# Two graph-network layers with node softmax and adjacency attention

A Trainium2 kernel in raw Bass, and a series of changes to it. Each change is traced through the code, then its result is given.

The kernel handles graphs in pairs, and each engine walks steps from -2 to `PAIRS + 3`, where `st.has(off)` tells whether a stage has a pair to work on in that step. Layer 0 normalises `xs`, forms q, k and v in `A`, softmaxes a node weight and writes `x1s`; layer 1 normalises `x1s`, builds masked attention in `alpha` and sums three terms, two of them propagated, in `DD`. Most PE products use a rounded part and a remainder of each operand, for example `w0_hi` and `w0_lo`. Rings of four slots hold `xs`, `adjs` and `x1s`, and each slot has its own DMA semaphore. Semaphores that count pairs or steps order the engines, while weight loads and folded constants are prepared in the peeled first steps.

## The inputs

The reference program's inputs, by name, type and shape:

~~~text
x: float32 [128, 128, 256]
adj: float32 [128, 128, 128]
L0_gnn_W_qk: float32 [128, 256]
L0_gnn_W_v: float32 [256, 256]
L1_gnn_Wv: float32 [256, 256]
L1_gnn_bv: float32 [256]
L1_gnn_aw: float32 [512, 1]
L1_gnn_ab: float32 [1]
L1_gnn_Wk: float32 [3, 256, 256]
L1_gnn_bk: float32 [3, 256]
~~~

## The kernel

This version passes the check below.

~~~python
from collections import namedtuple
from contextlib import ExitStack
import numpy as np
import concourse.bass as bass
from concourse import mybir
ALU = mybir.AluOpType
ACT = mybir.ActivationFunctionType
AX_X = mybir.AxisListType.X
F32 = mybir.dt.float32
F32R = mybir.dt.float32r
P = 128
G = 2
RING = 4
EPS = 1e-5
SLOPE = 0.2
TINY = 1e-12
class Step(namedtuple("Step", "base j pairs peeled")):
    def has(self, off):
        return not self.peeled or 0 <= self.base + self.j + off < self.pairs
    def pair(self, off):
        return self.base + (self.j + off)
    def slot(self, off):
        return (self.j + off) % RING
    def done(self, off):
        return self.base + (self.j + off + 1)
    def stepped(self, back=0):
        return self.base + (self.j + 1 - FIRST - back)
    def landed(self, off):
        return self.base * (16 // RING) + 16 * ((self.j + off) // RING + 1)
    @property
    def filling(self):
        return self.peeled and self.base + self.j < RING
    def at(self, number):
        return self.peeled and self.base + self.j == number
FIRST = -2
def over_steps(eng, pairs, step):
    last = pairs + 4
    lo, hi = 2 * RING, (pairs - 3) // RING * RING
    for s in range(FIRST, lo):
        step(Step(s // RING * RING, s % RING, pairs, True))
    with eng.Fori(lo // RING, hi // RING) as turn:
        for j in range(RING):
            step(Step(turn * RING, j, pairs, False))
    for s in range(hi, last):
        step(Step(s // RING * RING, s % RING, pairs, True))
def build(nc, x, adj2, wqk_t, wv_t, w1v_t, w1_bv, w1_aw, w1_ab, w1_wk, w1_bk, out):
    B, N, D = x.shape
    E2 = wqk_t.shape[1]
    E = E2 // 2
    K = w1_wk.shape[0]
    PAIRS = B // G
    C = D // P
    assert N == P and D == 2 * P and E2 == P and K == 3 and B % (G * RING) == 0
    QKV = E2 + D
    PS = D + 2
    SJ, SI = D, D + 1
    SCORE = 1.0 / float(E) ** 0.5
    x_pairs = x.rearrange("(p g) n d -> p n g d", g=G)
    out_pairs = out.rearrange("(p g) n d -> p n g d", g=G)
    adj_pairs = adj2.rearrange("(p g) n t m -> p n g (t m)", g=G)
    with ExitStack() as ctx:
        def sb(name, shape, dt=F32):
            return ctx.enter_context(nc.sbuf_tensor(name, shape, dt))
        def ps(name, shape):
            return ctx.enter_context(nc.psum_tensor(name, shape, F32))
        def sem(name):
            return ctx.enter_context(nc.semaphore(name))
        ident = sb("ident", [P, P])
        eps_c = sb("eps_c", [P, 2 * G])
        mhalf = sb("mhalf", [P, 2 * G])
        zero_c = sb("zero_c", [P, 2 * G])
        slope_c = sb("slope_c", [P, G])
        ones_k = sb("ones_k", [K, P])
        w0_f = sb("w0_f", [P, C, QKV])
        w2_f = sb("w2_f", [P, C, PS])
        w01_f = sb("w01_f", [P, C, 2 * D])
        w0_hi, w0_lo = sb("w0_hi", [P, C, QKV], F32R), sb("w0_lo", [P, C, QKV], F32R)
        w2_hi, w2_lo = sb("w2_hi", [P, C, PS], F32R), sb("w2_lo", [P, C, PS], F32R)
        w01_hi, w01_lo = sb("w01_hi", [P, C, 2 * D], F32R), sb("w01_lo", [P, C, 2 * D], F32R)
        wvt_f = sb("wvt_f", [P, C, D])
        aw_f = sb("aw_f", [P, C, 2])
        bv_f = sb("bv_f", [P, C])
        ab_f = sb("ab_f", [P, 1])
        bk_f = sb("bk_f", [K, D])
        bk_sum = sb("bk_sum", [P, D])
        e_const = sb("e_const", [P, 1])
        e_part, e_sum = sb("e_part", [P, 2]), sb("e_sum", [P, 1])
        xs = sb("xs", [P, RING, G, D])
        adjs = sb("adjs", [P, RING, G, 2 * N])
        x1s = sb("x1s", [P, RING, G, D])
        qkvs = sb("qkvs", [P, 2, G, QKV])
        stats = sb("stats", [P, 2, G, 6])
        carrier = sb("carrier", [P, 1])
        mv = sb("mv", [P, 2, G, 2])
        vareps, rstd = sb("vareps", [P, 2, G]), sb("rstd", [P, 2, G])
        mr, nmr = sb("mr", [P, 2, G]), sb("nmr", [P, 2, G])
        xn0, xn1 = sb("xn0", [P, G, D]), sb("xn1", [P, G, D])
        h0_hi, h0_lo = sb("h0_hi", [P, C, G, N], F32R), sb("h0_lo", [P, C, G, N], F32R)
        h1_hi, h1_lo = sb("h1_hi", [P, C, G, N], F32R), sb("h1_lo", [P, C, G, N], F32R)
        qak = sb("qak", [P, G, E])
        wcol = sb("wcol", [P, P])
        wmax, wbias = sb("wmax", [G, 1]), sb("wbias", [G, 1])
        wexp = sb("wexp", [G, N])
        wprob = sb("wprob", [P, N])
        wden, wrec = sb("wden", [G, 1]), sb("wrec", [G, 1])
        wsm = sb("wsm", [P, G])
        p2s = sb("p2s", [P, G, PS])
        p2_hi, p2_lo = sb("p2_hi", [P, G, D], F32R), sb("p2_lo", [P, G, D], F32R)
        b1, b2 = sb("b1", [P, G]), sb("b2", [P, G])
        e1, e2, emax = sb("e1", [P, G, N]), sb("e2", [P, G, N]), sb("emax", [P, G, N])
        alpha, tnat = sb("alpha", [P, G, N]), sb("tnat", [P, G, N])
        tt_hi, tt_lo = sb("tt_hi", [P, G, N], F32R), sb("tt_lo", [P, G, N], F32R)
        rsum, rsum1, rinv = sb("rsum", [P, G]), sb("rsum1", [P, G]), sb("rinv", [P, G])
        hb = sb("hb", [P, G, D])
        u_hi, u_lo = sb("u_hi", [P, G, D], F32R), sb("u_lo", [P, G, D], F32R)
        A = ps("A", [P, G, 512])
        AK = QKV
        CC = ps("CC", [P, G, 512])
        DD = ps("DD", [P, G, 512])
        T0 = ps("T0", [P, 512])
        T1 = ps("T1", [P, 512])
        T0h = T0[:, :].rearrange("p (c g n) -> p c g n", c=C, g=G)
        T1h = T1[:, :].rearrange("p (c g n) -> p c g n", c=C, g=G)
        T0t = T0[:, 0:G * N].rearrange("p (g n) -> p g n", g=G)
        x_in = [sem(f"x_in{r}") for r in range(RING)]
        adj_in = [sem(f"adj_in{r}") for r in range(RING)]
        out_done = [sem(f"out_done{r}") for r in range(RING)]
        w0_in, fold_in, w01_in, w2_in = sem("w0_in"), sem("fold_in"), sem("w01_in"), sem("w2_in")
        consts, consts2 = sem("consts"), sem("consts2")
        fold_done, e_const_ready, w_hi, w_lo = sem("fold_done"), sem("e_const_ready"), sem("w_hi"), sem("w_lo")
        w2_ready, bk_sum_ready = sem("w2_ready"), sem("bk_sum_ready")
        stats0_ready, stats1_ready, xn0_ready, xn1_ready = (
            sem("stats0_ready"), sem("stats1_ready"), sem("xn0_ready"), sem("xn1_ready"))
        mv_ready, vareps_ready, rstd_ready, mr_ready, norm_ready = (
            sem("mv_ready"), sem("vareps_ready"), sem("rstd_ready"), sem("mr_ready"), sem("norm_ready"))
        tr0_done, h0_hi_ready, h0_lo_ready = sem("tr0_done"), sem("h0_hi_ready"), sem("h0_lo_ready")
        tr1_done, h1_hi_ready, h1_lo_ready = sem("tr1_done"), sem("h1_hi_ready"), sem("h1_lo_ready")
        qkv_done, qkv_saved, adjk_done, w_ready = (sem("qkv_done"), sem("qkv_saved"), sem("adjk_done"),
                                                   sem("w_ready"))
        wt_done, wmax_ready, wbias_ready, wexp_ready = (sem("wt_done"), sem("wmax_ready"), sem("wbias_ready"),
                                                        sem("wexp_ready"))
        wrec_ready, wprob_ready, wb_done, wsm_ready, x1_ready = (
            sem("wrec_ready"), sem("wprob_ready"), sem("wb_done"), sem("wsm_ready"), sem("x1_ready"))
        p2_done, p2_saved, p2_hi_ready, p2_lo_ready = (sem("p2_done"), sem("p2_saved"), sem("p2_hi_ready"),
                                                       sem("p2_lo_ready"))
        sjt_done, b1_ready, bias_ready, exps_ready = (sem("sjt_done"), sem("b1_ready"), sem("bias_ready"),
                                                      sem("exps_ready"))
        emax_ready, alpha_ready, rsum1_ready, rinv_ready, t_ready = (
            sem("emax_ready"), sem("alpha_ready"), sem("rsum1_ready"), sem("rinv_ready"), sem("t_ready"))
        tt_done, tt_hi_ready, tt_lo_ready = sem("tt_done"), sem("tt_hi_ready"), sem("tt_lo_ready")
        u_done, u_hi_ready, u_lo_ready = sem("u_done"), sem("u_hi_ready"), sem("u_lo_ready")
        h_done = [sem(f"h_done{g}") for g in range(G)]
        hb_ready = [sem(f"hb_ready{g}") for g in range(G)]
        y_ready = sem("y_ready")
        block = ctx.enter_context(nc.Block())
        @block.sync
        def _(sp):
            def load_x(pair, slot):
                sp.dma_start(xs[:, slot], x_pairs[pair]).then_inc(x_in[slot], 16)
            def load_adj(pair, slot):
                sp.dma_start(adjs[:, slot], adj_pairs[pair]).then_inc(adj_in[slot], 16)
            load_x(0, 0)
            sp.dma_start(w0_f[:, :, 0:E2], wqk_t.rearrange("(c p) e -> p c e", p=P)).then_inc(w0_in, 16)
            sp.dma_start(w0_f[:, :, E2:QKV], wv_t.rearrange("(c p) e -> p c e", p=P)).then_inc(w0_in, 16)
            load_x(1, 1)
            load_adj(0, 0)
            sp.dma_start(wvt_f[:, :, :], w1v_t.rearrange("(c p) e -> p c e", p=P)).then_inc(fold_in, 16)
            sp.dma_start(aw_f[:, :, :], w1_aw.rearrange("(c p) t -> p c t", p=P)).then_inc(fold_in, 16)
            sp.dma_start(bv_f[:, :], w1_bv[:, :]).then_inc(fold_in, 16)
            sp.dma_start(ab_f[:, :], w1_ab.rearrange("(a o) -> a o", a=1).broadcast_to([P, 1])).then_inc(fold_in, 16)
            load_x(2, 2)
            wk_v = w1_wk.rearrange("k (c p) e -> k p c e", p=P)
            for k in range(2):
                sp.dma_start(w01_f[:, :, k * D:(k + 1) * D], wk_v[k]).then_inc(w01_in, 16)
            sp.dma_start(bk_f[:, :], w1_bk[:, :]).then_inc(fold_in, 16)
            sp.dma_start(w2_f[:, :, 0:D], wk_v[2]).then_inc(w2_in, 16)
            def step(st):
                if st.has(3) and st.has(0):
                    if st.has(-1):
                        sp.wait_ge(x1_ready, st.done(-1))
                    load_x(st.pair(3), st.slot(3))
                if st.has(-4):
                    sp.wait_ge(y_ready, st.done(-4))
                    sp.dma_start(out_pairs[st.pair(-4)], x1s[:, st.slot(-4)]).then_inc(out_done[st.slot(-4)], 16)
                if st.has(1) and st.has(0):
                    if st.has(-3):
                        sp.wait_ge(alpha_ready, st.done(-3))
                    load_adj(st.pair(1), st.slot(1))
            over_steps(sp, PAIRS, step)
            for r in range(RING):
                sp.wait_ge(out_done[r], 16 * (PAIRS // RING))
        @block.gpsimd
        def _(pool):
            pool.memset(ident[:, :], 0.0).then_inc(consts, 1)
            pool.wait_ge(consts, 1)
            pool.affine_select(out=ident[:, :], in_=ident[:, :], compare_op=ALU.not_equal, fill=1.0, base=0,
                               pattern=[[-1, P]], channel_multiplier=1).then_inc(consts, 1)
            pool.memset(eps_c[:, :], EPS).then_inc(consts, 1)
            pool.memset(mhalf[:, :], -0.5).then_inc(consts, 1)
            pool.memset(zero_c[:, :], 0.0).then_inc(consts, 1)
            pool.memset(slope_c[:, :], SLOPE).then_inc(consts, 1)
            pool.wait_ge(consts, 6)
            def step(st):
                if st.at(1):
                    pool.wait_ge(w_hi, 2)
                    pool.tensor_tensor(out=w01_lo[:, :, :], in0=w01_f[:, :, :], in1=w01_hi[:, :, :].bitcast(F32),
                                       op=ALU.subtract).then_inc(w_lo, 1)
                    pool.wait_ge(w_hi, 3)
                    pool.tensor_tensor(out=w2_lo[:, :, :], in0=w2_f[:, :, :], in1=w2_hi[:, :, :].bitcast(F32),
                                       op=ALU.subtract).then_inc(w_lo, 1)
                if st.has(2) or st.has(-2):
                    pool.wait_ge(mv_ready, st.stepped())
                    pool.tensor_tensor(out=vareps[:, :, :].rearrange("p l g -> p (l g)"),
                                       in0=mv[:, :, :, 1].rearrange("p l g -> p (l g)"),
                                       in1=eps_c[:, :], op=ALU.add).then_inc(vareps_ready, 1)
                if st.has(-3):
                    if st.at(3):
                        pool.wait_ge(e_const_ready, 3)
                    pool.wait_ge(p2_saved, st.done(-3))
                    pool.tensor_tensor(out=b1[:, :], in0=p2s[:, :, SI], in1=e_const[:, :].broadcast_to([P, G]),
                                       op=ALU.add).then_inc(b1_ready, 1)
                    pool.wait_ge(b1_ready, st.done(-3))
                    pool.tensor_tensor(out=b2[:, :], in0=b1[:, :], in1=slope_c[:, :],
                                       op=ALU.mult).then_inc(bias_ready, 1)
                if st.has(2) or st.has(-2):
                    if st.has(1):
                        pool.wait_ge(xn0_ready, st.done(1))
                    if st.has(-3):
                        pool.wait_ge(xn1_ready, st.done(-3))
                    pool.wait_ge(vareps_ready, st.stepped())
                    pool.tensor_tensor(out=rstd[:, :, :].rearrange("p l g -> p (l g)"),
                                       in0=vareps[:, :, :].rearrange("p l g -> p (l g)"),
                                       in1=mhalf[:, :], op=ALU.pow).then_inc(rstd_ready, 1)
                    pool.wait_ge(rstd_ready, st.stepped())
                    pool.tensor_tensor(out=mr[:, :, :].rearrange("p l g -> p (l g)"),
                                       in0=mv[:, :, :, 0].rearrange("p l g -> p (l g)"),
                                       in1=rstd[:, :, :].rearrange("p l g -> p (l g)"),
                                       op=ALU.mult).then_inc(mr_ready, 1)
                    pool.wait_ge(mr_ready, st.stepped())
                    pool.tensor_tensor(out=nmr[:, :, :].rearrange("p l g -> p (l g)"), in0=zero_c[:, :],
                                       in1=mr[:, :, :].rearrange("p l g -> p (l g)"),
                                       op=ALU.subtract).then_inc(norm_ready, 1)
                if st.has(-3):
                    pool.wait_ge(p2_hi_ready, st.done(-3))
                    pool.tensor_tensor(out=p2_lo[:, :, :], in0=p2s[:, :, 0:D], in1=p2_hi[:, :, :].bitcast(F32),
                                       op=ALU.subtract).then_inc(p2_lo_ready, 1)
            over_steps(pool, PAIRS, step)
        @block.scalar
        def _(act):
            def norm_x(st):
                act.wait_ge(norm_ready, st.stepped(1))
                for g in range(G):
                    last = act.activation(xn0[:, g], xs[:, st.slot(1), g], ACT.Identity,
                                          bias=nmr[:, 0, g:g + 1], scale=rstd[:, 0, g:g + 1])
                last.then_inc(xn0_ready, 1)
            def step(st):
                if st.at(FIRST):
                    act.wait_ge(w0_in, 32)
                    act.activation(w0_hi[:, :, :], w0_f[:, :, :], ACT.Copy).then_inc(w_hi, 1)
                if st.at(0):
                    act.wait_ge(w01_in, 32)
                    act.activation(w01_hi[:, :, :], w01_f[:, :, :], ACT.Copy).then_inc(w_hi, 1)
                if st.at(1):
                    act.wait_ge(w2_ready, 1)
                    act.activation(w2_hi[:, :, :], w2_f[:, :, :], ACT.Copy).then_inc(w_hi, 1)
                if st.has(-4):
                    act.wait_ge(rinv_ready, st.done(-4))
                    for g in range(G):
                        last = act.activation(tnat[:, g], alpha[:, g], ACT.Copy, scale=rinv[:, g:g + 1])
                    last.then_inc(t_ready, 1)
                if st.has(-3):
                    act.wait_ge(tr1_done, st.done(-3))
                    act.activation(h1_hi[:, :, :, :], T1h, ACT.Relu).then_inc(h1_hi_ready, 1)
                if st.has(-4):
                    act.wait_ge(tt_done, st.done(-4))
                    act.activation(tt_hi[:, :, :], T0t, ACT.Copy).then_inc(tt_hi_ready, 1)
                if st.has(-1):
                    act.wait_ge(wbias_ready, st.done(-1))
                    act.activation(wexp[:, :], CC[0:G, 1, 0:N], ACT.Exp, bias=wbias[:, :], scale=SCORE,
                                   accum_out=wden[:, :]).then_inc(wexp_ready, 1)
                if st.has(1) and st.filling:
                    norm_x(st)
                if st.has(0):
                    act.wait_ge(qkv_done, st.done(0))
                    act.activation(qkvs[:, st.j % 2], A[:, :, 0:QKV], ACT.Copy).then_inc(qkv_saved, 1)
                if st.has(-4):
                    act.wait_ge(u_done, st.done(-4))
                    act.activation(u_hi[:, :, :], DD[:, :, D:2 * D], ACT.Copy).then_inc(u_hi_ready, 1)
                if st.has(1) and not st.filling:
                    norm_x(st)
                if st.has(-3):
                    act.wait_ge(p2_done, st.done(-3))
                    if st.has(-4):
                        act.wait_ge(p2_lo_ready, st.done(-4))
                    act.activation(p2s[:, :, :], CC[:, :, 0:PS], ACT.Copy).then_inc(p2_saved, 1)
                    act.activation(p2_hi[:, :, :], CC[:, :, 0:D], ACT.Copy).then_inc(p2_hi_ready, 1)
                if st.has(-3):
                    act.wait_ge(bias_ready, st.done(-3))
                    act.wait_ge(sjt_done, st.done(-3))
                    for g in range(G):
                        act.activation(e1[:, g], A[:, g, 0:N], ACT.Exp, bias=b1[:, g:g + 1])
                        last = act.activation(e2[:, g], A[:, g, 0:N], ACT.Exp, bias=b2[:, g:g + 1], scale=SLOPE)
                    last.then_inc(exps_ready, 1)
                if st.has(1):
                    act.wait_ge(tr0_done, st.done(1))
                    act.activation(h0_hi[:, :, :, :], T0h, ACT.Relu).then_inc(h0_hi_ready, 1)
                if st.has(-2):
                    act.wait_ge(norm_ready, st.stepped())
                    for g in range(G):
                        last = act.activation(xn1[:, g], x1s[:, st.slot(-2), g], ACT.Identity,
                                              bias=nmr[:, 1, g:g + 1], scale=rstd[:, 1, g:g + 1])
                    last.then_inc(xn1_ready, 1)
            over_steps(act, PAIRS, step)
        @block.vector
        def _(dve):
            dve.memset(ones_k[:, :], 1.0).then_inc(consts2, 1)
            dve.memset(wcol[:, :], 0.0).then_inc(consts2, 1)
            dve.memset(mv[:, :, :, :], 1.0).then_inc(consts2, 1)
            dve.memset(wprob[:, :], 0.0).then_inc(consts2, 1)
            dve.wait_ge(consts2, 4)
            def read_softmax(st):
                dve.wait_ge(wb_done, st.done(-1))
                dve.tensor_copy(out=wsm[:, :], in_=T1[:, 0:G]).then_inc(wsm_ready, 1)
            def make_x1(st):
                if st.has(-5):
                    dve.wait_ge(out_done[st.slot(-5)], st.landed(-5))
                dve.wait_ge(wsm_ready, st.done(-1))
                for g in range(G):
                    last = dve.scalar_tensor_tensor(out=x1s[:, st.slot(-1), g],
                                                    in0=qkvs[:, (st.j - 1) % 2, g, E2:QKV],
                                                    scalar=wsm[:, g:g + 1], in1=xs[:, st.slot(-1), g],
                                                    op0=ALU.mult, op1=ALU.add)
                last.then_inc(x1_ready, 1)
            def split_w0():
                dve.wait_ge(w_hi, 1)
                dve.tensor_tensor(out=w0_lo[:, :, :], in0=w0_f[:, :, :], in1=w0_hi[:, :, :].bitcast(F32),
                                  op=ALU.subtract).then_inc(w_lo, 1)
            def fold_attention_constants():
                dve.wait_ge(w2_in, 16)
                dve.wait_ge(fold_done, 1)
                dve.tensor_copy(out=w2_f[:, :, D:PS], in_=DD[:, 0, 0:2 * C].rearrange("p (c t) -> p c t", c=C)
                                ).then_inc(w2_ready, 1)
                dve.tensor_copy(out=bk_sum[:, :], in_=DD[:, 0, D:2 * D]).then_inc(bk_sum_ready, 1)
                dve.tensor_copy(out=e_part[:, :], in_=DD[:, 0, 2 * C:2 * C + 2]).then_inc(e_const_ready, 1)
                dve.wait_ge(e_const_ready, 1)
                dve.tensor_tensor(out=e_sum[:, :], in0=e_part[:, 0:1], in1=e_part[:, 1:2],
                                  op=ALU.add).then_inc(e_const_ready, 1)
                dve.wait_ge(e_const_ready, 2)
                dve.tensor_tensor(out=e_const[:, :], in0=e_sum[:, :], in1=ab_f[:, :],
                                  op=ALU.add).then_inc(e_const_ready, 1)
            def step(st):
                if st.has(-2):
                    dve.wait_ge(x1_ready, st.done(-2))
                    dve.wait_ge(mv_ready, st.stepped(1))
                    for g in range(G):
                        last = dve.bn_stats(out=stats[:, 1, g], in_=x1s[:, st.slot(-2), g])
                    last.then_inc(stats1_ready, 1)
                if st.has(-1):
                    dve.wait_ge(wt_done, st.done(-1))
                    dve.reduce_max(wmax[:, :], CC[0:G, 1, 0:N], AX_X).then_inc(wmax_ready, 1)
                    dve.wait_ge(wmax_ready, st.done(-1))
                    dve.tensor_scalar(out=wbias[:, :], in0=wmax[:, :], scalar1=-SCORE, scalar2=None,
                                      op0=ALU.mult).then_inc(wbias_ready, 1)
                if st.has(-4):
                    dve.wait_ge(tt_hi_ready, st.done(-4))
                    dve.tensor_tensor(out=tt_lo[:, :, :], in0=T0t, in1=tt_hi[:, :, :].bitcast(F32),
                                      op=ALU.subtract).then_inc(tt_lo_ready, 1)
                if st.has(-3):
                    dve.wait_ge(h1_hi_ready, st.done(-3))
                    dve.scalar_tensor_tensor(out=h1_lo[:, :, :, :].rearrange("p c g n -> p (c g n)"), in0=T1[:, :],
                                             scalar=0.0,
                                             in1=h1_hi[:, :, :, :].rearrange("p c g n -> p (c g n)").bitcast(F32),
                                             op0=ALU.max, op1=ALU.subtract).then_inc(h1_lo_ready, 1)
                if st.has(-1):
                    dve.wait_ge(wexp_ready, st.done(-1))
                    dve.reciprocal(out=wrec[:, :], in_=wden[:, :]).then_inc(wrec_ready, 1)
                    dve.wait_ge(wrec_ready, st.done(-1))
                    dve.tensor_scalar(out=wprob[0:G, :], in0=wexp[:, :], scalar1=wrec[:, :], scalar2=None,
                                      op0=ALU.mult).then_inc(wprob_ready, 1)
                if st.has(2):
                    if st.has(1):
                        dve.wait_ge(mv_ready, st.stepped(1))
                    dve.wait_ge(x_in[st.slot(2)], st.landed(2))
                    for g in range(G):
                        last = dve.bn_stats(out=stats[:, 0, g], in_=xs[:, st.slot(2), g])
                    last.then_inc(stats0_ready, 1)
                if st.has(-4):
                    dve.wait_ge(u_hi_ready, st.done(-4))
                    dve.tensor_tensor(out=u_lo[:, :, :], in0=DD[:, :, D:2 * D], in1=u_hi[:, :, :].bitcast(F32),
                                      op=ALU.subtract).then_inc(u_lo_ready, 1)
                if st.has(2) or st.has(-2):
                    if not st.at(FIRST):
                        dve.wait_ge(norm_ready, st.stepped(1))
                    if st.has(2):
                        dve.wait_ge(stats0_ready, st.done(2))
                    else:
                        dve.wait_ge(stats1_ready, st.done(-2))
                    dve.memset(carrier[:, :], 0.0)
                    for layer in ([0] if st.has(2) else []) + ([1] if st.has(-2) else []):
                        for g in range(G):
                            last = dve.bn_aggr(out=mv[:, layer, g], in_=stats[:, layer, g])
                    last.then_inc(mv_ready, 1)
                if st.at(FIRST):
                    split_w0()
                if st.has(-1) and st.filling:
                    read_softmax(st)
                    make_x1(st)
                if st.has(0):
                    dve.wait_ge(adjk_done, st.done(0))
                    for g in range(G):
                        last = dve.scalar_tensor_tensor(out=qak[:, g], in0=A[:, g, AK:AK + E], scalar=1.0,
                                                        in1=qkvs[:, st.j % 2, g, 0:E], op0=ALU.mult, op1=ALU.mult,
                                                        accum_out=wcol[:, g:g + 1])
                    last.then_inc(w_ready, 1)
                def add_bias(g):
                    dve.wait_ge(h_done[g], st.done(-4))
                    dve.tensor_tensor(out=hb[:, g], in0=DD[:, g, 0:D], in1=bk_sum[:, :],
                                      op=ALU.add).then_inc(hb_ready[g], 1)
                if st.has(-4):
                    if st.at(4):
                        dve.wait_ge(bk_sum_ready, 1)
                    else:
                        dve.wait_ge(y_ready, st.done(-5))
                    add_bias(0)
                if st.has(-1) and not st.filling:
                    read_softmax(st)
                if st.has(-4):
                    add_bias(1)
                if st.has(-1) and not st.filling:
                    make_x1(st)
                if st.has(-3):
                    dve.wait_ge(exps_ready, st.done(-3))
                    dve.tensor_tensor(out=emax[:, :, :], in0=e1[:, :, :], in1=e2[:, :, :],
                                      op=ALU.max).then_inc(emax_ready, 1)
                    if st.has(-4):
                        dve.wait_ge(t_ready, st.done(-4))
                    dve.wait_ge(adj_in[st.slot(-3)], st.landed(-3))
                    dve.wait_ge(emax_ready, st.done(-3))
                    for g in range(G):
                        last = dve.scalar_tensor_tensor(out=alpha[:, g], in0=emax[:, g], scalar=1.0,
                                                        in1=adjs[:, st.slot(-3), g, N:2 * N], op0=ALU.mult,
                                                        op1=ALU.mult, accum_out=rsum[:, g:g + 1])
                    last.then_inc(alpha_ready, 1)
                    dve.wait_ge(alpha_ready, st.done(-3))
                    dve.tensor_scalar(out=rsum1[:, :], in0=rsum[:, :], scalar1=TINY, scalar2=None,
                                      op0=ALU.add).then_inc(rsum1_ready, 1)
                    dve.wait_ge(rsum1_ready, st.done(-3))
                    dve.reciprocal(out=rinv[:, :], in_=rsum1[:, :]).then_inc(rinv_ready, 1)
                if st.has(1):
                    dve.wait_ge(h0_hi_ready, st.done(1))
                    dve.scalar_tensor_tensor(out=h0_lo[:, :, :, :].rearrange("p c g n -> p (c g n)"), in0=T0[:, :],
                                             scalar=0.0,
                                             in1=h0_hi[:, :, :, :].rearrange("p c g n -> p (c g n)").bitcast(F32),
                                             op0=ALU.max, op1=ALU.subtract).then_inc(h0_lo_ready, 1)
                if st.has(-4):
                    dve.wait_ge(hb_ready[G - 1], st.done(-4))
                    dve.scalar_tensor_tensor(out=x1s[:, st.slot(-4)], in0=hb[:, :, :], scalar=0.0,
                                             in1=x1s[:, st.slot(-4)], op0=ALU.max, op1=ALU.add).then_inc(y_ready, 1)
                if st.at(0):
                    fold_attention_constants()
            over_steps(dve, PAIRS, step)
        @block.tensor
        def _(pe):
            def weigh_hi(out_, g, h_hi, w_hi_, w_lo_):
                for c in range(C):
                    for n, w in enumerate((w_hi_, w_lo_)):
                        nc.tensor.matmul(out_, h_hi[:, c, g], w[:, c], start=(c == 0 and n == 0), stop=False)
            def weigh_lo(out_, g, h_lo, w_hi_, stop=True):
                for c in range(C):
                    last = nc.tensor.matmul(out_, h_lo[:, c, g], w_hi_[:, c], start=False, stop=stop and c == C - 1)
                return last
            def propagate(out_, g, t, v, stop=False, **group):
                return nc.tensor.matmul(out_, t[:, g], v[:, g], start=False, stop=stop, **group)
            def transpose_h(out_, src):
                for c in range(C):
                    for g in range(G):
                        last = nc.tensor.transpose(out_[:, c, g], src[:, g, c * P:(c + 1) * P], ident[:, :])
                return last
            def softmax_to_columns(st):
                if st.has(-3):
                    pe.wait_ge(h1_lo_ready, st.done(-3))
                pe.wait_ge(wprob_ready, st.done(-1))
                nc.tensor.transpose(T1[:, 0:N], wprob[:, :], ident[:, :]).then_inc(wb_done, 1)
            def transpose_xn0(st):
                pe.wait_ge(xn0_ready, st.done(1))
                transpose_h(T0h, xn0).then_inc(tr0_done, 1)
            def fold_attention_weights():
                pe.wait_ge(fold_in, 80)
                for c in range(C):
                    for k in range(C):
                        nc.tensor.matmul(DD[:, 0, 2 * c:2 * c + 2], wvt_f[:, k, c * P:(c + 1) * P], aw_f[:, k],
                                         start=(k == 0), stop=(k == C - 1))
                for k in range(C):
                    nc.tensor.matmul(DD[:, 0, 2 * C:2 * C + 2], bv_f[:, k:k + 1].broadcast_to([P, P]),
                                            aw_f[:, k], start=(k == 0), stop=(k == C - 1))
                last = nc.tensor.matmul(DD[:, 0, D:2 * D], ones_k[:, :], bk_f[:, :], start=True, stop=True)
                last.then_inc(fold_done, 1)
            pe.wait_ge(consts, 6)
            pe.wait_ge(consts2, 4)
            def step(st):
                if st.has(0):
                    if st.at(0):
                        pe.wait_ge(w_lo, 1)
                    if st.has(-4):
                        pe.wait_ge(exps_ready, st.done(-4))
                    elif st.has(-1):
                        pe.wait_ge(w_ready, st.done(-1))
                    pe.wait_ge(h0_hi_ready, st.done(0))
                    weigh_hi(A[:, 0, 0:QKV], 0, h0_hi, w0_hi, w0_lo)
                if st.has(-3):
                    if st.at(3):
                        pe.wait_ge(w_lo, 3)
                    pe.wait_ge(wsm_ready, st.done(-2) if st.has(-2) else st.done(-3))
                    pe.wait_ge(xn1_ready, st.done(-3))
                    transpose_h(T1h, xn1).then_inc(tr1_done, 1)
                if st.has(-1):
                    if st.has(-4):
                        pe.wait_ge(p2_hi_ready, st.done(-4))
                    pe.wait_ge(w_ready, st.done(-1))
                    nc.tensor.transpose(CC[:, 1, 0:N], wcol[:, :], ident[:, :]).then_inc(wt_done, 1)
                if st.has(-4):
                    if st.has(0):
                        pe.wait_ge(h0_lo_ready, st.done(0))
                    pe.wait_ge(t_ready, st.done(-4))
                    for g in range(G):
                        last = nc.tensor.transpose(T0t[:, g], tnat[:, g], ident[:, :])
                    last.then_inc(tt_done, 1)
                if st.has(0):
                    pe.wait_ge(h0_lo_ready, st.done(0))
                    weigh_lo(A[:, 0, 0:QKV], 0, h0_lo, w0_hi)
                if st.has(0):
                    weigh_hi(A[:, 1, 0:QKV], 1, h0_hi, w0_hi, w0_lo)
                    weigh_lo(A[:, 1, 0:QKV], 1, h0_lo, w0_hi).then_inc(qkv_done, 1)
                if st.has(-4):
                    pe.wait_ge(p2_lo_ready, st.done(-4))
                    pe.wait_ge(tt_hi_ready, st.done(-4))
                    for g in range(G):
                        propagate(DD[:, g, D:2 * D], g, tt_hi, p2_hi)
                        propagate(DD[:, g, D:2 * D], g, tt_hi, p2_lo)
                    pe.wait_ge(tt_lo_ready, st.done(-4))
                    for g in range(G):
                        last = propagate(DD[:, g, D:2 * D], g, tt_lo, p2_hi, stop=True)
                    last.then_inc(u_done, 1)
                if st.has(-1) and st.filling:
                    softmax_to_columns(st)
                if st.has(-3):
                    if st.has(-1):
                        pe.wait_ge(wexp_ready, st.done(-1))
                    if st.has(-4):
                        pe.wait_ge(p2_hi_ready, st.done(-4))
                    pe.wait_ge(h1_lo_ready, st.done(-3))
                    for g in range(G):
                        weigh_hi(CC[:, g, 0:PS], g, h1_hi, w2_hi, w2_lo)
                        last = weigh_lo(CC[:, g, 0:PS], g, h1_lo, w2_hi)
                    last.then_inc(p2_done, 1)
                if st.has(1) and st.filling:
                    transpose_xn0(st)
                if st.has(0):
                    pe.wait_ge(adj_in[st.slot(0)], st.landed(0))
                    pe.wait_ge(qkv_saved, st.done(0))
                    for g in range(G):
                        last = nc.tensor.matmul(A[:, g, AK:AK + E], adjs[:, st.slot(0), g, 0:N],
                                                qkvs[:, st.j % 2, g, E:E2], start=True, stop=True)
                    last.then_inc(adjk_done, 1)
                if st.has(-4):
                    pe.wait_ge(u_lo_ready, st.done(-4))
                    for g in range(G):
                        propagate(DD[:, g, 0:D], g, tt_hi, u_hi, skip_group_check=True)
                        propagate(DD[:, g, 0:D], g, tt_lo, u_hi, skip_group_check=True)
                        propagate(DD[:, g, 0:D], g, tt_hi, u_lo, stop=True,
                                  skip_group_check=True).then_inc(h_done[g], 1)
                if st.has(-1) and not st.filling:
                    softmax_to_columns(st)
                if st.has(-3):
                    if st.has(0):
                        pe.wait_ge(w_ready, st.done(0))
                    pe.wait_ge(p2_saved, st.done(-3))
                    for g in range(G):
                        last = nc.tensor.transpose(A[:, g, 0:N], p2s[:, g, SJ:SJ + 1].broadcast_to([P, P]),
                                                   ident[:, :])
                    last.then_inc(sjt_done, 1)
                if st.has(1) and not st.filling:
                    transpose_xn0(st)
                if st.has(-3):
                    for g in range(G):
                        if st.has(-4):
                            pe.wait_ge(hb_ready[g], st.done(-4))
                        weigh_hi(DD[:, g], g, h1_hi, w01_hi, w01_lo)
                        weigh_lo(DD[:, g], g, h1_lo, w01_hi, stop=False)
                if st.at(0):
                    fold_attention_weights()
            over_steps(pe, PAIRS, step)
def kernel(x, adj, L0_gnn_W_qk, L0_gnn_W_v, L1_gnn_Wv, L1_gnn_bv, L1_gnn_aw, L1_gnn_ab, L1_gnn_Wk, L1_gnn_bk):
    import concourse.bacc as bacc
    from concourse.bass_utils import run_bass_kernel_spmd
    nc = bacc.Bacc("TRN2", target_bir_lowering=False, num_devices=1)
    adj = np.asarray(adj)
    host = {
        "x": np.asarray(x),
        "adj2": np.stack([adj.transpose(0, 2, 1), adj], axis=2),
        "wqk_t": np.asarray(L0_gnn_W_qk).T,
        "wv_t": np.asarray(L0_gnn_W_v).T,
        "w1v_t": np.asarray(L1_gnn_Wv).T,
        "w1_bv": np.asarray(L1_gnn_bv).reshape(-1, P).T,
        "w1_aw": np.asarray(L1_gnn_aw).reshape(2, -1).T,
        "w1_ab": np.asarray(L1_gnn_ab),
        "w1_wk": np.asarray(L1_gnn_Wk),
        "w1_bk": np.asarray(L1_gnn_bk),
    }
    arrays, args = {}, []
    for name, a in host.items():
        arrays[f"{name}_dram"] = np.ascontiguousarray(a)
        args.append(nc.dram_tensor(f"{name}_dram", a.shape, mybir.dt.from_np(a.dtype), kind="ExternalInput").ap())
    args.append(nc.dram_tensor("out_dram", host["x"].shape, F32, kind="ExternalOutput").ap())
    build(nc, *args)
    result = run_bass_kernel_spmd(nc, [arrays], core_ids=[0])
    return result.results[0]["out_dram"]
~~~

## The check

Each version is built for the chip and then run in the instruction-level simulator with its race detector on. The run must end, and the outputs must be finite and agree with the reference within bounds. A version can fail by a data race (a PSUM bank conflict among them), a semaphore race, a deadlock, NaN or inf, wrong values, a read of memory that it has not written, or a refusal by the build. The simulator fills memory that was never written with NaN and refuses most reads of bytes that still belong to an earlier tile.

## Change 1, to the kernel above

~~~diff
--- before.py
+++ after.py
@@ -13,6 +13,7 @@
 RING = 4
 EPS = 1e-5
 SLOPE = 0.2
+WARM_UP = 14
 TINY = 1e-12
 class Step(namedtuple("Step", "base j pairs peeled")):
     def has(self, off):
@@ -164,16 +165,7 @@
             sp.dma_start(w0_f[:, :, E2:QKV], wv_t.rearrange("(c p) e -> p c e", p=P)).then_inc(w0_in, 16)
             load_x(1, 1)
             load_adj(0, 0)
-            sp.dma_start(wvt_f[:, :, :], w1v_t.rearrange("(c p) e -> p c e", p=P)).then_inc(fold_in, 16)
-            sp.dma_start(aw_f[:, :, :], w1_aw.rearrange("(c p) t -> p c t", p=P)).then_inc(fold_in, 16)
-            sp.dma_start(bv_f[:, :], w1_bv[:, :]).then_inc(fold_in, 16)
-            sp.dma_start(ab_f[:, :], w1_ab.rearrange("(a o) -> a o", a=1).broadcast_to([P, 1])).then_inc(fold_in, 16)
             load_x(2, 2)
-            wk_v = w1_wk.rearrange("k (c p) e -> k p c e", p=P)
-            for k in range(2):
-                sp.dma_start(w01_f[:, :, k * D:(k + 1) * D], wk_v[k]).then_inc(w01_in, 16)
-            sp.dma_start(bk_f[:, :], w1_bk[:, :]).then_inc(fold_in, 16)
-            sp.dma_start(w2_f[:, :, 0:D], wk_v[2]).then_inc(w2_in, 16)
             def step(st):
                 if st.has(3) and st.has(0):
                     if st.has(-1):
@@ -247,6 +239,16 @@
             over_steps(pool, PAIRS, step)
         @block.scalar
         def _(act):
+            act.wait_ge(w0_in, 32)
+            act.dma_start(wvt_f[:, :, :], w1v_t.rearrange("(c p) e -> p c e", p=P)).then_inc(fold_in, 16)
+            act.dma_start(aw_f[:, :, :], w1_aw.rearrange("(c p) t -> p c t", p=P)).then_inc(fold_in, 16)
+            act.dma_start(bv_f[:, :], w1_bv[:, :]).then_inc(fold_in, 16)
+            act.dma_start(ab_f[:, :], w1_ab.rearrange("(a o) -> a o", a=1).broadcast_to([P, 1])).then_inc(fold_in, 16)
+            wk_v = w1_wk.rearrange("k (c p) e -> k p c e", p=P)
+            for k in range(2):
+                act.dma_start(w01_f[:, :, k * D:(k + 1) * D], wk_v[k]).then_inc(w01_in, 16)
+            act.dma_start(bk_f[:, :], w1_bk[:, :]).then_inc(fold_in, 16)
+            act.dma_start(w2_f[:, :, 0:D], wk_v[2]).then_inc(w2_in, 16)
             def norm_x(st):
                 act.wait_ge(norm_ready, st.stepped(1))
                 for g in range(G):
@@ -255,7 +257,6 @@
                 last.then_inc(xn0_ready, 1)
             def step(st):
                 if st.at(FIRST):
-                    act.wait_ge(w0_in, 32)
                     act.activation(w0_hi[:, :, :], w0_f[:, :, :], ACT.Copy).then_inc(w_hi, 1)
                 if st.at(0):
                     act.wait_ge(w01_in, 32)
@@ -456,7 +457,7 @@
                     dve.wait_ge(hb_ready[G - 1], st.done(-4))
                     dve.scalar_tensor_tensor(out=x1s[:, st.slot(-4)], in0=hb[:, :, :], scalar=0.0,
                                              in1=x1s[:, st.slot(-4)], op0=ALU.max, op1=ALU.add).then_inc(y_ready, 1)
-                if st.at(0):
+                if st.at(-1):
                     fold_attention_constants()
             over_steps(dve, PAIRS, step)
         @block.tensor
~~~

The loads of `wvt_f`, `aw_f`, `bv_f`, `ab_f`, `w01_f`, `bk_f` and `w2_f` move from the sync queue to the scalar queue behind its `w0_in` wait, and `fold_attention_constants` moves one step earlier. Two things are to be checked: whether PE reaches `fold_done` at the end of step 0 without needing DVE work of step 0, and whether every reader of the moved loads is ordered after their arrival.

Before `fold_attention_constants` blocks on `fold_done` in step -1, DVE has signalled `w_lo` 1 from `split_w0`, `mv_ready` 2 and `h0_lo_ready` 1. In step 0 PE waits for `w_lo` 1, `h0_hi_ready` 1, `h0_lo_ready` 1, `xn0_ready` 2, `adj_in` slot 0 at 16, `qkv_saved` 1 and `fold_in` 80. Scalar gives `xn0_ready` 2 on `norm_ready` 2, which gpsimd produces in step -1 from `mv_ready` 2; `qkv_saved` 1 follows PE's own `qkv_done` 1. Every count exists without DVE's step 0, so `fold_done` is signalled.

Five moved loads add 16 each to `fold_in`. The Trainium skill (DMA: Bandwidth & Descriptors) says only the full increment means landed data, and 80 is all five. PE reads `wvt_f`, `aw_f`, `bv_f` and `bk_f` behind it; DVE reads `ab_f` behind `fold_done`. Scalar reads `w01_f` after `w01_in` 32 from two loads, gpsimd after `w_hi` 2. DVE waits for `w2_in` 16, and `w2_f` is read behind `w2_ready` and `w_hi` 3. Each reader follows its loads.

Verdict: it passes the check.

Result: the version passed the check.

## Change 2, to the kernel above

~~~diff
--- before.py
+++ after.py
@@ -255,7 +255,6 @@
                 last.then_inc(xn0_ready, 1)
             def step(st):
                 if st.at(FIRST):
-                    act.wait_ge(w0_in, 32)
                     act.activation(w0_hi[:, :, :], w0_f[:, :, :], ACT.Copy).then_inc(w_hi, 1)
                 if st.at(0):
                     act.wait_ge(w01_in, 32)
~~~

The scalar engine no longer waits for `w0_in` to reach 32 before it copies `w0_f` into `w0_hi` at the first step. Two things are to be checked: whether some other wait orders the `w0_hi` copy after both loads of `w0_f`, and whether the read of `w0_f` in `split_w0`, behind `w_hi`, is ordered after those loads.

At step -2 scalar's first branch is `if st.at(FIRST):`, and its body is now the activation that reads `w0_f[:, :, :]` into `w0_hi`. No instruction stands ahead of it on the scalar queue, so it starts at once. The sync engine issues `load_x(0, 0)`, then the load of `w0_f[:, :, 0:E2]`, then that of `w0_f[:, :, E2:QKV]`; each `w0_f` load adds 16 to `w0_in` when its bytes have landed. With the wait gone, scalar observes neither increment. The load's write of columns 0 to 127 and the activation's read of all 384 columns are on two queues with no order between them.

`split_w0` waits for `w_hi` 1, and the increment to 1 is carried by that same activation. It shows that the copy has finished and says nothing of the two loads, so DVE's read of `w0_f` is unordered as well. The scalar read is met first, because the DVE read stands behind its increment. The version has a data race on `w0_f`, and a chip could copy bytes from before the load.

Verdict: it fails with a data race.

Result: the version failed with a data race.

~~~text
RaceCondition: Single-core race (core 0)
WRITE(w0_f) without proper synchronization with prior op READ(w0_f) which is Activation instruction #1, but this WRITE is only synchronized with Activation instructions through #0. The current op is SDMA packets on HWDGE queue of SP (qSPDynamicHW) engines 0,1,2,3,4,5,6,7,8,9,10,11,12,13,14,15 (#1 on engine 0).
Prior Instruction I-554 : ACT Activation out=[dt.float32r@w0_hi_set:[[768, 128], [1, 768]]] in=[dt.float32@w0_f_set:[[768, 128], [1, 768]], 0, 1, 0] func=ActivationFunctionType.Copy  update:S[w_hi]++1
Current Instruction I-53 :  SP DMACopy out=[dt.float32@w0_f_set:[[768, 128], [384, 2], [1, 128]]] in=[dt.float32@wqk_t_dram_set:[[128, 128], [16384, 2], [1, 128]]] queue=qSPDynamicHW mode=Copy oob_is_err=True cce_op=AluOpType.bypass single_packet=False ant_dge_precooked=True  update:S[w0_in]+=16
~~~

## Change 3, on top of change 1

~~~diff
--- before.py
+++ after.py
@@ -498,6 +498,8 @@
                 last.then_inc(fold_done, 1)
             pe.wait_ge(consts, 6)
             pe.wait_ge(consts2, 4)
+            for _ in range(WARM_UP):
+                nc.tensor.matmul(DD[:, 1, 0:P], ident[:, :], ident[:, :], start=True, stop=True)
             def step(st):
                 if st.has(0):
                     if st.at(0):
@@ -588,7 +590,7 @@
                             pe.wait_ge(hb_ready[g], st.done(-4))
                         weigh_hi(DD[:, g], g, h1_hi, w01_hi, w01_lo)
                         weigh_lo(DD[:, g], g, h1_lo, w01_hi, stop=False)
-                if st.at(0):
+                if st.at(-1):
                     fold_attention_weights()
             over_steps(pe, PAIRS, step)
 def kernel(x, adj, L0_gnn_W_qk, L0_gnn_W_v, L1_gnn_Wv, L1_gnn_bv, L1_gnn_aw, L1_gnn_ab, L1_gnn_Wk, L1_gnn_bk):
~~~

PE gains `WARM_UP` matmuls of `ident` into `DD[:, 1, 0:P]` before its steps, and `fold_attention_weights` moves from the end of step 0 to the end of step -1. Two things are to be checked: whether the `fold_in` wait at step -1 can be met without later PE work, and whether the first later matmul into `DD[:, 1]` discards the data and written-bits that the warm-up leaves.

Scalar issues the five `fold_in` loads before its first step, behind `act.wait_ge(w0_in, 32)`, and `w0_in` is filled by two sync loads that wait for nothing. Five times 16 is the 80 that PE asks for. PE's step -1 holds `transpose_xn0` in front of the fold, and its `xn0_ready` 1 comes from `norm_ready` 1 and `mv_ready` 1, which gpsimd and DVE make from the first `xs` load. Nothing there needs later PE work. DVE, once past `h0_hi_ready` 1, waits for a `fold_done` that needs nothing more from DVE.

Each of the 14 warm-ups reads `ident` after `consts` 6 and writes 128 columns of `DD[:, 1]`, one bank of 512 fp32. The next matmul there is in step 3, where `weigh_hi(DD[:, g], g, h1_hi, w01_hi, w01_lo)` begins with `start=True` over 512 columns and 128 partitions. The Trainium skill (PSUM — Partial Sum Buffer) says such a matmul clears the written-bits of the bank in its quadrants and overwrites, and PE matmuls complete in program order. The warm-up data and bits are gone before a `propagate` in step 4.

Verdict: it passes the check.

Result: the version passed the check.

## Change 4, on top of change 3

~~~diff
--- before.py
+++ after.py
@@ -498,8 +498,6 @@
                 last.then_inc(fold_done, 1)
             pe.wait_ge(consts, 6)
             pe.wait_ge(consts2, 4)
-            for _ in range(WARM_UP):
-                nc.tensor.matmul(DD[:, 1, 0:P], ident[:, :], ident[:, :], start=True, stop=True)
             def step(st):
                 if st.has(0):
                     if st.at(0):
~~~

The `WARM_UP` matmuls of `ident` into `DD[:, 1, 0:P]` are removed, and the constant stays defined. Two things are to be checked: whether `weigh_hi` writes `DD[:, 1]` with `start=True` before any `propagate` accumulates there or DVE reads it, and whether `fold_attention_weights` sets up its own groups in `DD[:, 0]` without anything the removed matmuls left.

PE handles pair `s - 3` in the `weigh_hi(DD[:, g], g, h1_hi, w01_hi, w01_lo)` block and pair `s - 4` in its `propagate` blocks. Pair 0 is therefore weighed in step 3: four `weigh_hi` matmuls, the first with `start=True`, then two from `weigh_lo`, each over 512 columns and 128 partitions. That sets every written-bit of `DD[:, 1]`. The `start=False` products come in step 4, in front of that step's own weighing. Scalar reads `DD[:, :, D:2 * D]` after `u_done`, DVE reads it after `u_hi_ready`, and `add_bias` waits for `h_done[g]`. All of these follow the first write.

In `fold_attention_weights` the outputs are columns 0:2, 2:4, 4:6 and 256:512 of `DD[:, 0]`. Each group opens with `start=True` and ends before the next opens, and a start clears bits and not finished data. DVE copies 0:4, 256:512 and 4:6, exactly what was written. A bank is 512 fp32, so the removed matmuls used the other bank, and they carried no increment. The fold takes nothing from them.

Verdict: it passes the check.

Result: the version passed the check.

## Change 5, to the kernel above

~~~diff
--- before.py
+++ after.py
@@ -456,7 +456,7 @@
                     dve.wait_ge(hb_ready[G - 1], st.done(-4))
                     dve.scalar_tensor_tensor(out=x1s[:, st.slot(-4)], in0=hb[:, :, :], scalar=0.0,
                                              in1=x1s[:, st.slot(-4)], op0=ALU.max, op1=ALU.add).then_inc(y_ready, 1)
-                if st.at(0):
+                if st.at(-1):
                     fold_attention_constants()
             over_steps(dve, PAIRS, step)
         @block.tensor
~~~

DVE runs `fold_attention_constants` at the end of step -1 instead of step 0, while PE keeps `fold_attention_weights` at the end of step 0. Two things are to be checked: whether PE can signal `fold_done` in step 0 using only what DVE has signalled by step -1, and whether the scalar and gpsimd work that PE needs in step 0 is likewise free of DVE's step 0.

Ahead of the fold in step -1 DVE signals `consts2` 4, `w_lo` 1 (from `split_w0` in step -2), `mv_ready` 2 and `h0_lo_ready` 1. In step 0 the tests `has(-1)`, `has(-3)` and `has(-4)` are false, so PE's direct waits on DVE are `consts2` 4, `w_lo` 1 and `h0_lo_ready` 1. Its `fold_in` 80 is five sync loads of 16, issued before the sync steps. PE therefore needs nothing from DVE's step 0 directly.

From scalar PE needs `h0_hi_ready` 1, made in step -1 after `tr0_done` 1, then `xn0_ready` 2 and `qkv_saved` 1 in step 0. `qkv_saved` follows PE's `qkv_done` 1, and scalar's `w01_in` 32 comes from sync loads. `xn0_ready` 2 needs `norm_ready` 2, which gpsimd makes in step -1 from `mv_ready` 2 and `xn0_ready` 1. Gpsimd's step 0 does wait for `mv_ready` 3 from DVE's step 0, but PE's step 0 depends on `norm_ready` 2 and not 3. `fold_done` arrives, and DVE goes on to step 0.

Verdict: it passes the check.

Result: the version passed the check.

## Change 6, on top of change 3

~~~diff
--- before.py
+++ after.py
@@ -457,7 +457,7 @@
                     dve.wait_ge(hb_ready[G - 1], st.done(-4))
                     dve.scalar_tensor_tensor(out=x1s[:, st.slot(-4)], in0=hb[:, :, :], scalar=0.0,
                                              in1=x1s[:, st.slot(-4)], op0=ALU.max, op1=ALU.add).then_inc(y_ready, 1)
-                if st.at(-1):
+                if st.at(0):
                     fold_attention_constants()
             over_steps(dve, PAIRS, step)
         @block.tensor
~~~

DVE runs `fold_attention_constants` at the end of step 0 instead of step -1, while PE keeps `fold_attention_weights` at the end of step -1. Two things are to be checked: whether the results in `DD[:, 0]` stay untouched until DVE has copied them all, and whether `w2_ready` reaches the scalar engine's wait in step 1 without DVE's step 0 needing work behind that wait.

PE fills `DD[:, 0]` at the end of step -1. Its other writes there are under `st.has(-4)` and `st.has(-3)`, first true in step 3, where `weigh_hi(DD[:, g], g, h1_hi, w01_hi, w01_lo)` starts. Ahead of that line PE waits for `h1_lo_ready` 1, which DVE signals in step 3. DVE's three copies of `DD[:, 0]` stand in the fold at the end of step 0, and `dve.wait_ge(e_const_ready, 1)` holds DVE until the last of them, `e_part`, is complete; the Trainium skill (PSUM — Partial Sum Buffer) calls the VectorE queue strict FIFO. The copies finish before the overwrite.

DVE's step 0 waits for `x_in` slot 2 at 16, `mv_ready` 2, `norm_ready` 2, `stats0_ready` 3, `adjk_done` 1 and `h0_hi_ready` 2, then `w2_in` 16 and `fold_done` 1. PE makes `adjk_done` 1 after `xn0_ready` 2 and `qkv_saved` 1, and scalar makes `h0_hi_ready` 2 after `tr0_done` 2. All three scalar signals belong to its step 0, in front of `act.wait_ge(w2_ready, 1)` in step 1. `w2_ready` 1 therefore arrives and scalar proceeds.

Verdict: it passes the check.

Result: the version passed the check.
